# A change to a kernel

A Trainium2 kernel in raw Bass. Each change is traced through the code before it is run; then its result is given, and at the end why.

## The inputs

From the reference program:

~~~python
kernel_name = 'mk_gnn_ffn_d2_gnn_r8_2bf898'
~~~

The reference program's inputs, by name, type and shape:

~~~text
x: float32 [6250, 256]
src: int32 [106250]
dst: int32 [106250]
edge_attr_3: float32 [106250, 3]
L0_gnn_W: float32 [256, 256]
L0_gnn_a_src: float32 [8, 32]
L0_gnn_a_dst: float32 [8, 32]
L0_gnn_edge_W: float32 [256, 3]
L0_gnn_edge_b: float32 [256]
L0_gnn_bias: float32 [256]
L0_ffn_W_fx: float32 [256, 512]
L0_ffn_b_fx: float32 [512]
L0_ffn_W_x: float32 [256, 512]
L0_ffn_b_x: float32 [512]
L0_ffn_W_slice: float32 [64, 64]
L0_ffn_b_slice: float32 [64]
L0_ffn_W_q: float32 [64, 64]
L0_ffn_W_k: float32 [64, 64]
L0_ffn_W_v: float32 [64, 64]
L0_ffn_W_out: float32 [512, 256]
L0_ffn_b_out: float32 [256]
L0_ffn_temperature: float32 [1, 8, 1, 1]
L1_gnn_W_u: float32 [8, 256]
L1_gnn_b_u: float32 [8]
L1_gnn_W_v: float32 [8, 256]
L1_ffn_Wr: float32 [256, 8]
L1_ffn_br: float32 [8]
L1_ffn_ln_g: float32 [8, 256]
L1_ffn_ln_b: float32 [8, 256]
L1_ffn_W1: float32 [8, 256, 1024]
L1_ffn_b1: float32 [8, 1024]
L1_ffn_W2: float32 [8, 1024, 256]
L1_ffn_b2: float32 [8, 256]
~~~

## The kernel

This version passes the check below. Parts that the changes do not touch are left out, as marked.

~~~python
import numpy as np
import concourse.bass as bass
from concourse import mybir
from contextlib import ExitStack
F32 = mybir.dt.float32
BF16 = mybir.dt.bfloat16
I32 = mybir.dt.int32
ALU = mybir.AluOpType
ACT = mybir.ActivationFunctionType
AX = mybir.AxisListType.X
N = 6250
E = 106250
# ... lines 13 to 16 left out
NT = N // P
EP = E // P
Q = 128
QT = -(-N // Q)
NPAD = QT * Q
QL = N - (QT - 1) * Q
# ... lines 23 to 34 left out
X = 8
HID = 1024
MT = 106
# ... lines 38 to 43 left out
    def link(self, ins, wait=True):
# ... lines 45 to 48 left out
    def wait(self, n=None):
# ... lines 50 to 56 left out
def over(ap, axis, n):
    a = ap.unsqueeze(axis)
    shape = list(a.shape)
    shape[axis] = n
    return a.broadcast_to(shape)
def peeled(eng, n, body):
    body(0, True)
    with eng.Fori(1, n) as u:
        body(u, False)
class Mem:
    def __init__(self, nc, stack):
        self.nc, self.stack, self.sems = nc, stack, []
        stack.callback(self.clear)
    def clear(self):
        if self.sems:
            self.nc.clear_and_free_semaphores(self.sems)
            self.nc.all_engine_barrier()
    def sb(self, name, shape, dt=F32):
        return self.stack.enter_context(self.nc.sbuf_tensor(name, shape, dt))
    def ps(self, name, shape, dt=F32):
        return self.stack.enter_context(self.nc.psum_tensor(name, shape, dt))
    def sem(self, name):
        self.sems.append(self.nc.alloc_semaphore(name))
        return self.sems[-1]
class Norm:
# ... lines 82 to 87 left out
    def statistics(self, eng, v, x):
        n = self.unroll
        with eng.Fori(0, self.nt // n) as u:
# ... lines 91 to 111 left out
def sort_nodes(nc, K, ins, dr):
    with ExitStack() as stack:
        m = Mem(nc, stack)
# ... lines 115 to 117 left out
def prepare(nc, K, ins, dr, kept):
    with ExitStack() as stack:
        m = Mem(nc, stack)
# ... lines 121 to 133 left out
        R = 5
# ... lines 135 to 146 left out
        x_in = m.sem("p_x_in"); e_in = m.sem("p_e_in"); w_in = m.sem("p_w_in"); d_in = m.sem("p_d_in")
# ... lines 148 to 150 left out
        idx_ok = m.sem("p_idx_ok"); landed = [m.sem(f"p_landed{r}") for r in range(R)]
# ... lines 152 to 154 left out
        with nc.Block() as block:
            @block.sync
            def _(sp):
                sp.dma_start(dst0[:], ins["dst"].rearrange("(p e) -> p e", p=P)[:, 0:1], allow_slow_non_contiguous=True).then_inc(d_in, 16)
                sp.dma_start(x[:], ins["x"].rearrange("(p t) c -> p t c", t=NT)).then_inc(x_in, 16)
# ... lines 160 to 165 left out
                sp.dma_start(dr["rows0"][N:NPAD, :], zrow[:]).then_inc(misc_out, 16)
# ... lines 167 to 174 left out
            def _(pool):
# ... lines 176 to 207 left out
                def gather(u, r):
                    pool.wait_ge(idx_ok, u * R + (r + 1))
                    pool.sem_inc(pace, 1)
                    pool.indirect_dma_start(out=drow[:, r, :], out_offset=None, in_=dview,
                                            in_offset=bass.IndirectOffsetOnAxis(ap=idx[r][:, 0:1], axis=0)
                                            ).then_inc(landed[r], 16)
                with pool.Fori(0, NT // R) as u:
# ... lines 215 to 217 left out
            def _(dve):
# ... lines 219 to 221 left out
                dve.wait_ge(d_in, 16)
# ... lines 223 to 234 left out
                dve.wait_ge(x_in, 16)
# ... lines 236 to 243 left out
                for r in range(R):
                    v.tensor_copy(idx[r][:], blk_i[:, r:r + 1]).then_inc(idx_ok, 1)
                def count(u, r, more):
# ... lines 247 to 251 left out
                    if more:
                        v.tensor_copy(idx[r][:], blk_i[:, bass.ds(t + R, 1)]).then_inc(idx_ok, 1)
                    return last
                with dve.Fori(0, NT // R - 1) as u:
# ... lines 256 to 287 left out
def order(nc, K, dr, kept):
    with ExitStack() as stack:
        m = Mem(nc, stack)
        x, row, wx, RB = kept.x, kept.row, kept.wx, kept.RB
        rstd, nbias = kept.norm.rstd, kept.norm.nbias
        W = 2 * RB
# ... lines 294 to 308 left out
        R = 5
# ... lines 310 to 329 left out
        rows0 = dr["rows0"][0:N, :].rearrange("(p t) c -> p t c", t=NT)
        cols = [(a, min(a + 8, NT)) for a in range(0, NT, 8)]
        with nc.Block() as block:
            @block.sync
            def _(sp):
# ... lines 335 to 337 left out
                with sp.Fori(0, NT // W) as u:
                    for r in range(W):
                        sp.wait_ge(row_ok, W * u + (r + 1))
                        sp.dma_start(rows0[:, bass.ds(W * u + r, 1), :].rearrange("p a c -> p (a c)"), row[:, r % RB, :]).then_inc(row_out[r % RB], 16)
# ... lines 342 to 346 left out
                sp.dma_start(K["pt"][:], dr["noderec"].rearrange("(t q) c -> q t c", q=Q)).then_inc(pt_in, 16)
# ... lines 348 to 375 left out
            def _(pool):
                pool.iota(rec[:, :, 0], pattern=[[1, NT]], base=0, channel_multiplier=NT).then_inc(iota_ok, 1)
                def scatter(u, r):
                    pool.wait_ge(ready, u * R + (r + 1))
                    pool.sem_inc(pace, 1)
                    pool.indirect_dma_start(out=dr["noderec"], out_offset=bass.IndirectOffsetOnAxis(ap=idx[r][:, 0:1], axis=0),
                                            in_=srow[r][:], in_offset=None).then_inc(sent[r], 16)
                with pool.Fori(0, NT // R) as u:
# ... lines 384 to 386 left out
            def _(dve):
# ... lines 388 to 409 left out
                ch.link(v.reduce_sum(posf[:], rank[:], axis=AX))
# ... lines 411 to 421 left out
                v.tensor_copy(K["rp"][:], K["pt"][:, :, 1])
                v.tensor_copy(K["deg"][:], K["pt"][:, :, 2]).then_inc(deg_ok, 1)
                dve.wait_ge(dT_ok, 1)
                ch.link(v.reduce_max(dmax[:], pD[:], axis=AX))
# ... lines 426 to 434 left out
                v.tensor_copy(K["wt"][:, 0:QT], pC[:, 1, 0:QT])
                v.tensor_scalar(tail[:, 0:1], pC[:, 0, QT:QT + 1], 3.0, None, ALU.add)
                ch.link(v.tensor_scalar(tail[:, 2:3], pC[:, 1, QT:QT + 1], 4.0, None, ALU.add))
                v.tensor_scalar(tail[:, 1:2], tail[:, 0:1], 2, None, ALU.arith_shift_right)
                ch.link(v.tensor_scalar(K["wt"][:, QT + 1:QT + 2], tail[:, 2:3], 2, None, ALU.arith_shift_right))
                v.tensor_scalar(K["ct"][:, QT + 1:QT + 2], tail[:, 1:2], -2.0, None, ALU.add)
                v.tensor_scalar(K["wt"][:, QT:QT + 1], K["wt"][:, QT + 1:QT + 2], 4.0, None, ALU.mult)
                ch.link(v.tensor_scalar(K["ct"][:, QT:QT + 1], tail[:, 1:2], 4.0, None, ALU.mult))
                v.tensor_scalar(K["lt"][:], K["ct"][:, 1:QT + 1], -1.0, None, ALU.add)
            @block.tensor
            def _(pe):
                t_ = nc.tensor
                pe.wait_ge(hot_ok, 1)
                for j, (a, b) in enumerate(cols):
                    w = (b - a) * NB
                    h = hot[:, a:b, :].rearrange("p t b -> p (t b)")
                    if j:
                        pe.wait_ge(taken, j)
                    t_.matmul(pR[:, 0:w], K["tri"][0:P, 0:P], h, start=True, stop=True)
                    t_.matmul(pTt[:, 0:w], K["ones"][0:P, 0:P], h, start=True, stop=True).then_inc(mm_ok, 1)
                def turn(t, b):
                    pe.wait_ge(xn_ok, t + 1)
                    for k in range(2):
                        last = t_.transpose(pT[b][:, k, 0:P], xn[:, b, k * 128:(k + 1) * 128], K["ident"][0:P, 0:P])
                    last.then_inc(t_ok, 1)
                def product(t, b, early):
                    pe.wait_ge(xnT_ok, t + 1)
                    if not early:
                        pe.sem_inc(pace, 1)
                        pe.wait_ge(row_ok, t - 1)
                    for k in range(2):
                        last = t_.matmul(pH[b][:, 0:D + 2 * H], xnT[:, b, k, :], wx[:, k, :], start=(k == 0), stop=(k == 1))
                    last.then_inc(h_ok, 1)
                def group(u, first, last_group):
                    for r in range(W):
                        if r < W - 1 or not last_group:
                            turn(W * u + (r + 1), (r + 1) % 2)
                        product(W * u + r, r % 2, first and r < 2)
                turn(0, 0)
                paired(pe, NT // W, group)
                pe.wait_ge(deg_ok, 1)
                t_.transpose(pD[:], K["deg"][:], K["ident"][:]).then_inc(dT_ok, 1)
                pe.wait_ge(cnt_ok, 1)
                t_.matmul(pC[0:1, 0, 0:QT + 1], cf[:], K["tri"][0:QT, 0:QT + 1], start=True, stop=True)
# ... lines 479 to 485 stand in the diff
    widx = m.sb("x_widx", [Q, B], I32)
    y = m.sb("x_y", [Q, 1])
    last_e = m.sb("x_last_e", [Q, 1])
    back = m.sb("x_back", [Q, 1])
    left = m.sb("x_left", [Q, 1])
# ... lines 491 to 497 stand in the diff
    def of_tile(eng, t):
        return (eng.value_load(K["wt"][0:1, bass.ds(t, 1)], min_val=0, max_val=WMAX - 1),
                eng.value_load(K["wt"][0:1, bass.ds(t + 1, 1)], min_val=1, max_val=WMAX))
    with nc.Block() as block:
        @block.gpsimd
        def _(pool):
# ... lines 504 to 512 stand in the diff
                if not (isinstance(f, int) and f < B):
                    pool.wait_ge(put, 16 * (f - B + 1))
# ... lines 515 to 529 stand in the diff
            act.wait_ge(const_ok, 2)
            with act.Fori(0, QT) as t:
                lo, hi = of_tile(act, t)
                act.wait_ge(ych, lo + t + 1)
                act.sem_inc(pace, 1)
                s.activation(y[:], K["y0"][:, bass.ds(t, 1)], ACT.Relu).then_inc(ych, 1)
                with act.Fori(lo, hi) as f:
                    act.wait_ge(masked, f + 1)
                    act.sem_inc(pace, 1)
                    act.wait_ge(ych, f + t + 2)
                    act.sem_inc(pace, 1)
                    s.activation(widx[:, bass.ds(f % B, 1)], y[:], ACT.Identity, bias=last_e[:], scale=-1.0).then_inc(idx_ok, 1)
                    s.activation(y[:], y[:], ACT.Relu, bias=back[:]).then_inc(ych, 1)
        @block.vector
        def _(dve):
            v = nc.vector
            v.memset(left[:], 0.0).then_inc(och, 1)
            v.memset(mk[:], 0.0).then_inc(masked, B)
            with dve.Fori(0, QT) as t:
                lo, hi = of_tile(dve, t)
                dve.wait_ge(och, lo + t + 1)
                dve.sem_inc(pace, 1)
                v.tensor_copy(left[:], K["deg"][:, bass.ds(t, 1)])
                v.tensor_copy(dcur[:], K["ct"][0:1, bass.ds(t, 1)]).then_inc(och, 1)
                with dve.Fori(lo, hi) as f:
                    dve.wait_ge(och, t + f + 2)
                    dve.sem_inc(pace, 1)
                    dve.wait_ge(win_ok, f + 1)
                    dve.sem_inc(pace, 1)
                    v.tensor_copy(dest[:, bass.ds(f % B, 1)], dcur[:])
                    v.tensor_scalar(mk[:], K["iota64"][:, 0:WIN * C], left[:], float(N), ALU.is_ge, ALU.mult).then_inc(mch, 1)
                    v.tensor_scalar(dcur[:], dcur[:], float(WIN), None, ALU.add)
                    v.tensor_scalar(left[:], left[:], -float(WIN * C), None, ALU.add).then_inc(och, 1)
                    dve.wait_ge(mch, f + 1)
                    dve.sem_inc(pace, 1)
                    src = win[:, bass.ds(f % B, 1), :, 0].rearrange("p a e -> p (a e)")
                    v.tensor_tensor(src, src, mk[:], ALU.max).then_inc(masked, 1)
        @block.sync
        def _(sp):
            n = fourth(sp)
            def store(u, first):
                for b in range(B):
                    f = B * u + b
                    sp.wait_ge(win_in[b], 16 * u + 16)
                    sp.sem_inc(win_ok, 1)
                    sp.wait_ge(masked, f + B + 1)
                    sp.sem_inc(pace, 1)
                    to = sp.value_load(dest[0:1, b:b + 1], min_val=0, max_val=CMAX - WIN)
                    if not (first and b == 0):
                        sp.wait_ge(put, 16 * f)
                    sp.dma_start(dr["slots"][bass.ds(to, WIN), :, :].rearrange("a q c -> q a c"),
                                 win[:, b, :, :].rearrange("p (a e) c -> p a (e c)", a=WIN)).then_inc(put, 16)
            peeled(sp, n, store)
            sp.wait_ge(put, 16 * B * n)
            sp.sem_inc(pace, 1)
def graph(nc, K, ins, dr, layer):
    first_layer = layer == 0
    rows_d, xk = dr[f"rows{layer}"], K["x"]
    L = f"g{layer}_"
    MW = D + H
    with ExitStack() as stack:
        m = Mem(nc, stack)
# ... lines 592 to 598 stand in the diff
        msg = m.sb(L + "msg", [Q, 2, C, MW])
        al = m.sb(L + "al", [Q, 2, (C + 1) * H])
        dd = m.sb(L + "dd", [Q, 2, (C + 1) * H])
        cs = m.sb(L + "cs", [Q, 2, H])
        accs = m.sb(L + "accs", [Q, 2, MW])
        den = m.sb(L + "den", [Q, H])
        accf = m.sb(L + "accf", [Q, MW])
        pA = m.ps(L + "pA", [Q, 2, 512])
        pp = m.ps(L + "pp", [Q, 512])
        if first_layer:
            LW = HD + 2
            ew = m.sb(L + "ew", [128, C, D])
            prod = m.sb(L + "prod", [Q, 2, C * H, LW])
            recT = m.sb(L + "recT", [128, 2, Q])
            pE = m.ps(L + "pE", [Q, 2, C * D])
            pRT = m.ps(L + "pRT", [REC, 512])
        else:
            sdst = K["sdst"]
            fin = m.sb(L + "fin", [Q, D])
        S = lambda n: m.sem(L + n)
# ... lines 619 to 625 stand in the diff
        def bounds(eng, t):
            return (eng.value_load(K["ct"][0:1, bass.ds(t, 1)], min_val=0, max_val=CMAX - 2 * WIN),
                    eng.value_load(K["lt"][0:1, bass.ds(t, 1)], min_val=2, max_val=CMAX - WIN))
        def by_tile(eng, body, end):
            def tile(t, lo, last):
                body(t, lo, True, False, False)
                with eng.Fori(lo + 1, last) as i:
                    body(t, i, False, False, False)
                body(t, last, False, True, isinstance(t, int) and t == QT - 1)
                return last
            tile(0, 0, bounds(eng, 0)[1])
            with eng.Fori(1, QT - 1) as t:
                tile(t, *bounds(eng, t))
            end(tile(QT - 1, *bounds(eng, QT - 1)))
        with nc.Block() as block:
            @block.sync
            def _(sp):
                n2 = groups(sp, K)
                if first_layer:
                    sp.wait_ge(w_zero, 2)
                    for j in range(C):
                        sp.dma_start(ew[4 * j + 1:4 * j + 4, j, :], ins["L0_gnn_edge_WT"]).then_inc(w_in, 16)
                        sp.dma_start(ew[REC:REC + 1, j, :], ins["L0_gnn_edge_b"].unsqueeze(0)).then_inc(w_in, 16)
                def load(u, r):
                    sp.dma_start(recs[:, r, :], dr["slots"][bass.ds(4 * u + r, 1), :, :].rearrange("a q c -> (a q) c").bitcast(F32)).then_inc(rec_in[r], 16)
                def relay(u, r):
                    sp.wait_ge(rows_in[r], 16 * C * (u + 1))
                    sp.sem_inc(rows_ok, 1)
                for r in range(R):
                    load(0, r)
                with sp.Fori(0, n2 + (2 if first_layer else 1)) as u:
                    for r in range(R):
                        relay(u, r)
                        if first_layer:
                            sp.wait_ge(recT_ps, 4 * u + (r + 1))
                            sp.sem_inc(pace, 1)
                        load(u + 1, r)
                if first_layer:
                    for r in range(R):
                        sp.wait_ge(rec_in[r], 16 * (n2 + 3))
                        sp.sem_inc(pace, 1)
                else:
                    for r in range(R):
                        relay(n2 + 1, r)
# ... lines 670 to 682 stand in the diff
                            pool.wait_ge(msg_ok, 4 * (u - 1) + (r + 1))
                            pool.sem_inc(pace, 1)
                        for j in range(C):
                            pool.indirect_dma_start(out=rows[:, r, j, :], out_offset=None, in_=rows_d,
                                                    in_offset=bass.IndirectOffsetOnAxis(ap=recs[:, r, 4 * j:4 * j + 1].bitcast(I32), axis=0)
                                                    ).then_inc(rows_in[r], 16)
# ... lines 689 to 695 stand in the diff
                    gather(u, False)
            @block.tensor
            def _(pe):
                t_ = nc.tensor
                n2 = groups(pe, K)
                def transpose(u, r):
                    first = isinstance(u, int) and u == 0 and r == 0
                    u, r = u + r // R, r % R
                    pe.wait_ge(rec_in[r], 16 * u + 16)
                    if not first:
                        pe.sem_inc(pace, 1)
                        pe.wait_ge(recT_ok, 4 * u + r)
                    t_.transpose(pRT[:, 0:Q], recs[:, r, :], K["ident"][:]).then_inc(recT_ps, 1)
                def encode(i, b, early):
                    pe.wait_ge(recT_ok, i + 1)
                    if not early:
                        pe.sem_inc(pace, 1)
                        pe.wait_ge(enc_free, i - 1)
                    for c in range(0, C * D, 512):
                        last = t_.matmul(pE[:, b, c:c + 512], recT[:, b, :], ew[:].rearrange("p c d -> p (c d)")[:, c:c + 512], start=True, stop=True)
                    last.then_inc(enc_ok, 1)
                def aggregate(i, b, first):
                    pe.wait_ge(msg_ok, i + 1)
                    pe.sem_inc(pace, 1)
                    if not first:
                        pe.wait_ge(acc_ok, i)
                        pe.sem_inc(pace, 1)
                    for j in range(C):
                        t_.matmul(pA[:, b, 0:MW], K["ident"][:], msg[:, b, j, :], start=(j == 0), stop=False)
                    pe.wait_ge(acc_ok, i + 1)
                    t_.matmul(pA[:, b, 0:MW], K["ident"][:], accs[:, b, :], start=False, stop=True).then_inc(agg_ok, 1)
                def group(u, first):
                    for r in range(R):
                        i = 4 * u + r
                        if first_layer:
                            encode(i + 2, r % 2, False)
                            transpose(u, r + 3)
                        if not (first and r == 0):
                            aggregate(i - 1, (r - 1) % 2, first and r == 1)
                pe.wait_ge(w_zero, 3)
                t_.matmul(pA[:, 1, 0:MW], K["ident"][:], accs[:, 0, :], start=True, stop=True).then_inc(agg_ok, 1)
                if first_layer:
                    pe.wait_ge(w_in, 32 * C)
                    transpose(0, 0)
                    transpose(0, 1)
                    encode(0, 0, True)
                    transpose(0, 2)
                    encode(1, 1, True)
                peeled(pe, n2 + 2, group)
                aggregate(4 * n2 + 7, 1, False)
            @block.scalar
            def _(act):
                s = nc.scalar
                def record(i, b, early):
                    act.wait_ge(recT_ps, i + 1)
                    act.sem_inc(pace, 1)
                    if not early:
                        act.wait_ge(enc_ok, i - 1)
# ... lines 754 to 759 stand in the diff
                        act.wait_ge(dd_ok, i - 1)
                        act.sem_inc(pace, 1)
                    to = prod[:, bass.ds(i % 2, 1), :, :].rearrange("p a (c h) w -> p (a c) h w", h=H)
                    s.activation(to[:, :, :, HD], rows[:, bass.ds(i % R, 1), :, D:D + H].rearrange("p a c w -> p (a c) w"), ACT.Copy)
                    s.activation(to[:, :, :, HD + 1], over(row_of(dall[:, bass.ds(t, 1), D + H:RW]), 1, C), ACT.Copy).then_inc(lane_ok, 1)
                def body(t, i, opens, closes, ends):
                    start = isinstance(i, int) and i == 0
                    b2 = bass.ds(i % 2, 1)
                    act.wait_ge(dd_ok, i + 1)
                    act.sem_inc(pace, 1)
                    if not start:
                        act.wait_ge(agg_ok, i)
                        act.sem_inc(pace, 1)
                    d_ = row_of(dd[:, b2, :])
                    s.activation(by_chunk_head(msg[:, b2, :, :])[:, :, :, HD], d_[:, 0:C * H].rearrange("p (c h) -> p c h", h=H), ACT.Exp)
                    s.activation(pp[:, 0:C * H], d_[:, 0:C * H], ACT.Exp).then_inc(pp_ok, 1)
                    if not opens:
                        s.activation(row_of(cs[:, b2, :]), d_[:, C * H:], ACT.Exp).then_inc(cs_ok, 1)
                    if first_layer and not ends:
                        lanes(t + 1 if closes else t, i + 1, start)
                    if first_layer:
                        record(i + 3, bass.ds((i + 1) % 2, 1), False)
                    act.wait_ge(agg_ok, i + 1)
                    act.sem_inc(pace, 1)
                    of, to = row_of(pA[:, bass.ds((i + 1) % 2, 1), 0:MW]), row_of(accs[:, b2, :])
                    if opens:
                        s.activation(accf[:], of, ACT.Copy).then_inc(cs_ok, 1)
                        s.activation(to, of, ACT.Copy, scale=0.0).then_inc(acc_ok, 1)
                    else:
                        act.wait_ge(cs_ok, i + 1)
                        act.sem_inc(pace, 1)
                        of, to = by_head(of), by_head(to)
                        for h in range(H):
                            last = s.activation(to[:, h, :], of[:, h, :], ACT.Copy, scale=row_of(cs[:, b2, h:h + 1]))
                        last.then_inc(acc_ok, 1)
                if first_layer:
                    act.wait_ge(w_zero, 3)
                    record(0, 0, True)
                    record(1, 1, True)
                    record(2, 0, False)
                    lanes(0, 0, True)
                by_tile(act, body, lambda n: None)
            @block.vector
            def _(dve):
                v = nc.vector
                NL = 3
                v.memset(al[:], 0.0).then_inc(w_zero, 1)
                if first_layer:
                    v.memset(recT[:], 1.0)
                    v.memset(ew[:], 0.0).then_inc(w_zero, 1)
                v.memset(accs[:], 0.0).then_inc(w_zero, 1 if first_layer else 2)
# ... lines 811 to 816 stand in the diff
                    to = prod[:, b2, :, 0:HD].rearrange("p a (c h) w -> p (a c) h w", h=H)
                    v.scalar_tensor_tensor(to, row_of(pE[:, b2, :]).rearrange("p (c h w) -> p c h w", c=C, h=H), 0.0,
                                           over(by_head(row_of(dall[:, bass.ds(t, 1), 0:D])), 1, C), ALU.max, ALU.mult).then_inc(enc_free, 1)
                def messages(i):
                    b2, b4 = bass.ds(i % 2, 1), bass.ds(i % R, 1)
                    dve.wait_ge(pp_ok, i + 1)
                    dve.sem_inc(pace, 1)
                    if first_layer:
                        to, of, by = by_chunk_head(msg[:, b2, :, :])[:, :, :, 0:HD], by_chunk_head(rows[:, b4, :, 0:D]), over(heads(pp[:, 0:C * H]), 3, HD)
                    else:
                        chans = lambda ap: ap.rearrange("p a c (w h) -> p (a c) w h", h=H)
                        to, of, by = chans(msg[:, b2, :, 0:D]), chans(rows[:, b4, :, 0:D]), over(heads(pp[:, 0:C * H]), 2, HD)
                    v.tensor_tensor(to, of, by, ALU.mult).then_inc(msg_ok, 1)
                def finish(t, got):
                    fc = Chain(dve, fch, (2 if first_layer else 3) * t)
                    fc.link(v.tensor_scalar(den[:], by_head(got)[:, :, HD], 1e-10, None, ALU.max))
                    fc.link(v.reciprocal(den[:], den[:]))
                    if first_layer:
                        to = row_of(dall[:, bass.ds(t, 1), 0:D])
                        v.tensor_tensor(by_head(to), by_head(got)[:, :, 0:HD], over(den[:], 2, HD), ALU.mult)
                    else:
                        fc.link(v.tensor_tensor(heads(fin[:]), heads(got[:, 0:D]), over(den[:], 1, HD), ALU.mult))
                        to = row_of(xk[:, bass.ds(t, 1), :])
                        v.tensor_tensor(to, to, fin[:], ALU.add).then_inc(x_ok, 1)
                def body(t, i, opens, closes, ends):
                    start = isinstance(i, int) and i == 0
                    b2, o2 = bass.ds(i % 2, 1), bass.ds((i + 1) % 2, 1)
                    ch = Chain(dve, cch, i * NL)
                    alb = row_of(al[:, b2, :])
                    mnb = row_of(al[:, o2, C * H:])
                    sc = alb[:, 0:C * H]
                    if first_layer:
                        dve.wait_ge(enc_free, i + 1)
                        dve.sem_inc(pace, 1)
                        dve.wait_ge(lane_ok, i + 1)
                        dve.sem_inc(pace, 1)
                        ch.link(v.reduce_sum(sc, prod[:, b2, :, :].rearrange("p a g w -> p (a g) w"), axis=AX), wait=False)
                    else:
                        dve.wait_ge(rows_ok, i + 1)
                        dve.sem_inc(pace, 1)
                        ch.link(v.tensor_tensor(heads(sc), rows[:, bass.ds(i % R, 1), :, D:D + H].rearrange("p a c w -> p (a c) w"),
                                                over(row_of(sdst[:, bass.ds(t, 1), :]), 1, C), ALU.add), wait=False)
                    if not start:
                        messages(i - 1)
# ... lines 861 to 863 left out
                    ch.link(v.reduce_max(mnb, alb[:, 0:n * H].rearrange("p (c h) -> p h c", h=H), axis=AX))
                    v.tensor_tensor(heads(row_of(dd[:, b2, :])[:, 0:n * H]), heads(alb[:, 0:n * H]), over(mnb, 1, n), ALU.subtract).then_inc(dd_ok, 1)
                    assert ch.n == NL, ch.n
                    if first_layer and not ends:
                        products(t + 1 if closes else t, i + 1)
                    if closes and not (isinstance(t, int) and t == 0):
                        dve.wait_ge(cs_ok, i)
                        dve.sem_inc(pace, 1)
                        finish(t - 1, accf[:])
                def end(i):
                    messages(i)
                    dve.wait_ge(agg_ok, i + 2)
                    dve.sem_inc(pace, 1)
                    finish(QT - 1, row_of(pA[:, bass.ds(i % 2, 1), 0:MW]))
                if first_layer:
                    products(0, 0)
                by_tile(dve, body, end)
        if first_layer:
            with nc.Block() as block:
                @block.vector
                def _(dve):
                    dve.wait_ge(x_in, 16 * QT)
                    nc.vector.tensor_tensor(xk[:], xk[:], dall[:, :, 0:D], ALU.add).then_inc(x_ok, 1)
                    dve.wait_ge(x_ok, 1)
def paired(eng, n, body):
    body(0, True, False)
    with eng.Fori(1, n - 1) as u:
        body(u, False, False)
    body(n - 1, False, True)
def slice_ffn(nc, K, ins, dr):
    with ExitStack() as stack:
        m = Mem(nc, stack)
# ... lines 896 to 909 left out
        with ExitStack() as s2:
            m2 = Mem(nc, s2)
            T = lambda n: m2.sem("f0_" + n)
# ... lines 913 to 920 left out
            x_in = T("x_in"); w_in = T("w_in")
            bxb_ok = T("bxb_ok"); w_ok = T("w_ok"); vch = T("vch"); stats = T("stats"); sq = T("sq"); done = T("done")
            with nc.Block() as block:
                @block.sync
                def _(sp):
                    sp.dma_start(bias[:], ins["L0_gnn_bias"].unsqueeze(0).broadcast_to([Q, D])).then_inc(x_in, 16)
# ... lines 927 to 952 left out
                def _(dve):
                    v = nc.vector
                    ch = Chain(dve, vch)
                    dve.wait_ge(x_in, 16)
# ... lines 957 to 973 left out
        with ExitStack() as s2:
            m2 = Mem(nc, s2)
            T = lambda n: m2.sem("f1_" + n)
            XB, W = 6, 6
# ... lines 978 to 988 left out
            zeroed = T("zeroed"); z_out = T("z_out")
            one = T("one"); xn_ok = T("xn_ok"); t_ok = T("t_ok"); xnT_ok = T("xnT_ok"); lg_ok = T("lg_ok"); sub_ok = T("sub_ok")
            exp_ok = T("exp_ok"); sw_ok = T("sw_ok"); s_ok = T("s_ok"); swT_ok = T("swT_ok"); fch = T("fch"); bch = T("bch"); pace = T("pace"); tok = T("tok")
            g3 = lambda ap: ap.rearrange("p (h g) -> p h g", h=FH)
            with nc.Block() as block:
# ... lines 994 to 1005 left out
                def _(pe):
                    t_ = nc.tensor
                    def turn(u, r):
                        pe.wait_ge(xn_ok, W * u + (r + 1))
                        if not (isinstance(u, int) and u == 0 and r == 0):
# ... lines 1011 to 1023 left out
                    def group(u, first, last_group):
                        for r in range(W + 1 if last_group else W):
# ... lines 1026 to 1031 left out
                            q = QL if ends else Q
# ... lines 1033 to 1086 left out
                def _(dve):
                    v = nc.vector
                    v.memset(xn[:, :, D:D + 1], 1.0).then_inc(one, 1)
                    def front(u, r, early):
# ... lines 1091 to 1098 left out
                        ch.link(v.reduce_max(top[:, b, :], g3(lg[:, b, :]), axis=AX))
                        v.tensor_tensor(g3(lg[:, b, :]), g3(lg[:, b, :]), over(top[:, b, :], 2, G), ALU.subtract).then_inc(sub_ok, 1)
                    def back(u, r, early):
# ... lines 1102 to 1105 left out
                        ch.link(v.reduce_sum(den[:, b, :], g3(lg[:, b, :]), axis=AX))
# ... lines 1107 to 1121 left out
        with ExitStack() as s2:
            m2 = Mem(nc, s2)
            T = lambda n: m2.sem("f2_" + n)
# ... lines 1125 to 1141 left out
            toP = T("toP"); toV = T("toV"); vch = T("vch"); exp_in = T("exp_in"); exp_out = T("exp_out")
            g3 = lambda ap: ap.rearrange("p (h g) -> p h g", h=FH)
            hs = lambda h: slice(h * G, (h + 1) * G)
            with nc.Block() as block:
# ... lines 1146 to 1189 left out
                def _(dve):
# ... lines 1191 to 1208 left out
                    ch.link(v.reduce_max(red[:], g3(pq[:]), axis=AX))
                    v.tensor_tensor(g3(at[:]), g3(pq[:]), over(red[:], 2, G), ALU.subtract).then_inc(exp_in, 1)
                    dve.wait_ge(exp_out, 1)
                    ch.link(v.reduce_sum(red[:], g3(at[:]), axis=AX))
# ... lines 1213 to 1222 left out
        with ExitStack() as s2:
            m2 = Mem(nc, s2)
            T = lambda n: m2.sem("f3_" + n)
# ... lines 1226 to 1231 left out
            RB, W = 6, 6
# ... lines 1233 to 1236 left out
            w_in = T("w_in"); init = T("init"); swb_ok = T("swb_ok"); y_ok = T("y_ok"); y_used = T("y_used"); vch = T("vch"); pace = T("pace")
            stats = T("stats"); sq = T("sq"); rst = T("rst"); xn_ok = T("xn_ok"); t_ok = T("t_ok"); xnT_ok = T("xnT_ok"); u_ok = T("u_ok")
            row_ok = T("row_ok"); row_out = [T(f"row_out{j}") for j in range(RB)]; copied = T("copied")
            with nc.Block() as block:
# ... lines 1241 to 1248 left out
                def _(pool):
# ... lines 1250 to 1258 left out
                    with pool.Fori(1, NU) as u:
# ... lines 1260 to 1262 left out
                    for t in range(QT):
                        q = QL if t == QT - 1 else Q
                        pool.wait_ge(row_ok, t + 1)
                        pool.indirect_dma_start(out=dr["rows1"], out_offset=bass.IndirectOffsetOnAxis(ap=K["pt"][0:q, t, 0:1], axis=0),
                                                in_=row[0:q, t % RB, :], in_offset=None).then_inc(row_out[t % RB], 16)
# ... lines 1268 to 1270 left out
                def _(pe):
# ... lines 1272 to 1283 left out
                    with pe.Fori(1, NU) as u:
# ... lines 1285 to 1334 left out
                def _(dve):
# ... lines 1336 to 1346 left out
                    with dve.Fori(0, NU) as u:
# ... lines 1348 to 1373 left out
def experts(nc, K, ins, dr, out):
    with ExitStack() as stack:
        m = Mem(nc, stack)
# ... lines 1377 to 1381 left out
        with ExitStack() as s2:
            m2 = Mem(nc, s2)
            T = lambda n: m2.sem("e0_" + n)
            x3 = K["x"]
            xt = m2.sb("e0_xt", [Q, QT, D])
            R = 4
# ... lines 1388 to 1410 left out
            own = m2.sb("e0_own", [1, MT, X])
# ... lines 1412 to 1421 left out
            w_in = T("w_in"); x_out = T("x_out"); iotas = T("iotas")
            vch = T("vch"); stats1 = T("stats1"); sq1 = T("sq1"); rst1 = T("rst1"); stats2 = T("stats2"); sq2 = T("sq2"); rst2 = T("rst2")
            xt_ok = T("xt_ok"); t_ok = T("t_ok"); xtT_ok = T("xtT_ok"); g_ok = T("g_ok"); g_used = T("g_used"); pace = T("pace")
            both_ok = T("both_ok"); r_ok = T("r_ok"); e_in = T("e_in"); e_out = T("e_out"); row_ok = T("row_ok"); idx_ok = T("idx_ok")
            sent = [T(f"sent{r}") for r in range(R)]
            with nc.Block() as block:
# ... lines 1428 to 1435 left out
                def _(pe):
# ... lines 1437 to 1462 left out
                    t_.matmul(pR[:, F:F + X], K["tri"][0:QL, :], both[0:QL, QT - 1, :], start=True, stop=True)
                    t_.matmul(pC[:, 0:F], K["ones"][:], full, start=True, stop=True)
                    t_.matmul(pC[:, F:F + X], K["ones"][0:QL, :], both[0:QL, QT - 1, :], start=True, stop=True).then_inc(r_ok, 1)
# ... lines 1466 to 1509 left out
                def _(dve):
# ... lines 1511 to 1524 left out
                    with dve.Fori(0, NU) as u:
# ... lines 1526 to 1532 left out
                    for k in range(2):
                        ch.link(v.reduce_max(best[k][:], src[:], axis=AX))
# ... lines 1535 to 1548 left out
                    for k in range(2):
                        v.tensor_copy(goals[:, k, :, 0], K["pt"][:, :, 0])
# ... lines 1551 to 1559 left out
                    ch.link(v.reduce_sum(cnt[:], tot[:], axis=AX))
# ... lines 1561 to 1568 left out
                    for k in range(2):
                        ch.link(v.tensor_tensor(tmp[:], rank[:], hot[k][:], ALU.mult))
                        ch.link(v.reduce_sum(posf[:], tmp[:], axis=AX))
                        ch.link(v.tensor_copy(pos[k][:], posf[:]))
                    def index(u, r, first):
# ... lines 1574 to 1579 left out
                        v.tensor_copy(xrow[:, r, :, D:XW], goals[:, :, bass.ds(t, 1), :].rearrange("p k a c -> p k (a c)")).then_inc(idx_ok, 1)
# ... lines 1581 to 1585 left out
                    ch.link(v.tensor_tensor(own[:], over(iota_t[:], 2, X), over(ends[0:1, :], 1, MT), ALU.is_ge))
                    ch.link(v.reduce_sum(ownf[:], own[:], axis=AX))
# ... lines 1588 to 1593 left out
                def _(pool):
                    pool.iota(iota_e[:], pattern=[[1, X]], base=0, channel_multiplier=0, allow_small_or_imprecise_dtypes=True).then_inc(iotas, 1)
                    pool.iota(iota_t[:], pattern=[[1, MT]], base=0, channel_multiplier=0, allow_small_or_imprecise_dtypes=True).then_inc(iotas, 1)
                    for t in range(QT):
                        q = QL if t == QT - 1 else Q
                        pool.indirect_dma_start(out=dr["x3"], out_offset=bass.IndirectOffsetOnAxis(ap=K["pt"][0:q, t, 0:1], axis=0),
                                                in_=x3[0:q, t, :], in_offset=None).then_inc(x_out, 16)
                    def scatter(u, r, q):
                        pool.wait_ge(idx_ok, u * R + (r + 1))
# ... lines 1603 to 1605 left out
                        for k in range(2):
                            pool.indirect_dma_start(out=dr["xs"], out_offset=bass.IndirectOffsetOnAxis(ap=idx[r][k][0:q, 0:1], axis=0),
                                                    in_=xrow[0:q, r, k, :], in_offset=None).then_inc(sent[r], 16)
                    with pool.Fori(0, QT // R) as u:
                        for r in range(R):
                            scatter(u, r, Q)
                    scatter(QT // R, 0, QL)
# ... lines 1613 to 1615 left out
        with ExitStack() as s2:
            m2 = Mem(nc, s2)
            T = lambda n: m2.sem("e1_" + n)
# ... lines 1619 to 1634 left out
            w_in = T("w_in"); x_in = [T("x_in0"), T("x_in1")]; xT_ps = T("xT_ps"); xT_ok = T("xT_ok"); h_ok = T("h_ok"); g_ok = T("g_ok")
            hT_ps = T("hT_ps"); hT_ok = T("hT_ok"); y_ok = T("y_ok"); ys_ok = T("ys_ok"); y_out = T("y_out"); sch = T("sch"); pace = T("pace")
            goal_in = T("goal_in"); b_in = T("b_in"); hb_ok = T("hb_ok"); ab_in = T("ab_in")
            last_pair = lambda eng: eng.value_load(owner[0:1, MT:MT + 1], min_val=LEAST // 2 - 2, max_val=MT // 2 - 2) + 1
            def pairs_of_tiles(eng, n, body):
                body(0, True, False)
                with eng.Fori(1, n) as u:
                    body(u, False, False)
                body(n, False, True)
            with nc.Block() as block:
                @block.sync
                def _(sp):
                    def load(u, b):
                        sp.dma_start(xs[:, b, :], dr["xs"].rearrange("(t q) c -> t q c", q=Q)[bass.ds(2 * u + b, 1), :, 0:D].rearrange("a q c -> (a q) c")).then_inc(x_in[b], 16)
# ... lines 1649 to 1653 left out
                    def step(u, first):
                        for b in range(2):
                            sp.wait_ge(xT_ps, 2 * u + (b + 1))
                            sp.sem_inc(pace, 1)
                            load(u + 1, b)
                    peeled(sp, n, step)
                @block.gpsimd
                def _(pool):
                    n = last_pair(pool)
                    pool.dma_start(goal[:], dr["xs"][:, D:XW].rearrange("(t q) o -> q t o", q=Q), allow_slow_non_contiguous=True).then_inc(goal_in, 16)
                    def add(u, first):
                        for b in range(2):
# ... lines 1666 to 1671 left out
                            pool.indirect_dma_start(out=dr["x3"], out_offset=bass.IndirectOffsetOnAxis(ap=goal_b[b][:, 0:1], axis=0),
                                                    in_=ys[:, b, :], in_offset=None, compute_op=ALU.add).then_inc(y_out, 16)
# ... lines 1674 to 1677 left out
                def _(pe):
# ... lines 1679 to 1681 left out
                    def rows_turn(u, b):
                        t = 2 * u + b
                        pe.wait_ge(x_in[b], 16 * u + 16)
                        if not (isinstance(t, int) and t == 0):
# ... lines 1686 to 1690 left out
                    def hidden(t, b, e):
                        pe.wait_ge(xT_ok, t + 1)
                        if not (isinstance(t, int) and t == 0):
# ... lines 1694 to 1700 left out
                    def units_turn(t, b):
                        pe.wait_ge(g_ok, t + 1)
                        if not (isinstance(t, int) and t == 0):
# ... lines 1704 to 1708 left out
                    def outputs(t, b, e):
                        pe.wait_ge(hT_ok, t + 1)
                        if not (isinstance(t, int) and t < 2):
# ... lines 1712 to 1734 left out
                def _(act):
# ... lines 1736 to 1741 left out
                    def affine(t, b):
                        e = act.value_load(owner[0:1, bass.ds(t, 1)], min_val=0, max_val=X - 1)
                        act.wait_ge(xT_ps, t + 1)
                        if not (isinstance(t, int) and t < 2):
# ... lines 1746 to 1765 left out
                def _(dve):
# ... lines 1767 to 1771 left out
                    def biased(t, b):
                        e = expert(t)
                        dve.wait_ge(h_ok, t + 1)
                        if not (isinstance(t, int) and t < 2):
# ... lines 1776 to 1800 left out
        with ExitStack() as s2:
            m2 = Mem(nc, s2)
            o_out = m2.sem("e2_o_out")
            B, W = 6, 6144
            part = lambda ap, g: ap[g * (W // B):(g + 1) * (W // B), :].rearrange("(p t) c -> p (t c)", p=128)
            with nc.Block() as block:
                @block.sync
                def _(sp):
                    for g in range(0, B, 2):
                        sp.dma_start(part(out, g), part(dr["x3"], g)).then_inc(o_out, 16)
                    sp.dma_start(out[W:N, :], dr["x3"][W:N, :]).then_inc(o_out, 16)
                    sp.wait_ge(o_out, 16 * (B + 1))
                @block.scalar
                def _(act):
                    for g in range(1, B, 2):
                        act.dma_start(part(out, g), part(dr["x3"], g)).then_inc(o_out, 16)
                    act.wait_ge(o_out, 16 * (B + 1))
def layouts(inputs):
    T = np.ascontiguousarray
    return {
        "L0_gnn_WT": T(np.asarray(inputs["L0_gnn_W"]).T),
        "L0_gnn_edge_WT": T(np.asarray(inputs["L0_gnn_edge_W"]).T),
        "L1_gnn_WuT": T(np.asarray(inputs["L1_gnn_W_u"]).T),
        "L1_gnn_WvT": T(np.asarray(inputs["L1_gnn_W_v"]).T),
        "L0_ffn_WxT": T(np.asarray(inputs["L0_ffn_W_x"]).T),
    }
def program(nc, ins, out):
    with ExitStack() as stack:
        m = Mem(nc, stack)
        K = {"ident": m.sb("k_ident", [128, 128]), "tri": m.sb("k_tri", [128, 128]), "ones": m.sb("k_ones", [128, 128]),
             "iota64": m.sb("k_iota64", [128, NB]), "padrec": m.sb("k_padrec", [NPAD - N, 4], I32), "pt": m.sb("k_pt", [Q, QT, 4], I32), "rp": m.sb("k_rp", [Q, QT]),
# ... lines 1832 to 1835 left out
        dr = {"rows0": scratch("rows0", (NPAD, RW)), "rows1": scratch("rows1", (NPAD, RW)),
# ... lines 1837 to 1865 left out
~~~

## The check

Each version is built for the chip and then run in the instruction-level simulator with its race detector on. The run must end, and the outputs must be finite and agree with the reference within bounds. A version can fail by a data race, a semaphore race, a deadlock, NaN or inf, wrong values, a read of memory that it has not written, or a refusal by the build. The simulator fills memory that was never written with NaN and refuses most reads of bytes that still belong to an earlier tile. The race detector takes semaphore waits and drains, with what follows from them, as order. Queue order serves between TensorE's matmuls and transposes, except in the row-tile case below; on another engine it does not order a compute instruction's write after an earlier compute instruction's read, whatever the distance. It also counts as data races, when nothing orders them, two engines on one PSUM bank and 32-partition quadrant, reads included; two matmuls from different row tiles of one tiling mode into one bank and quadrant; and two Pool instructions in which different Q7 cores both read or both write the same 16 partitions, the cores being counted from each operand's start partition. A wait on an engine's compute instruction covers its earlier compute instructions. Most reads of SBUF or PSUM bytes last written under another tensor's name are refused, padding included.

## Change 1, to the kernel above

~~~diff
--- before.py
+++ after.py
@@ -479,7 +479,7 @@
                 t_.matmul(pC[0:1, 1, 0:QT + 1], wf[:], K["tri"][0:QT, 0:QT + 1], start=True, stop=True).then_inc(pre_ok, 1)
 def groups(eng, K):
     return eng.value_load(K["ct"][0:1, QT + 1:QT + 2], min_val=1, max_val=CMAX // 4 - 4)
-def windows(nc, K, dr, m, dall):
+def windows(nc, K, dr, m):
     T = lambda n: m.sem("x_" + n)
     B = 4
     win = m.sb("x_win", [Q, B, WIN * C, 4], I32)
@@ -491,7 +491,7 @@
     mk = m.sb("x_mk", [Q, WIN * C])
     dcur = m.sb("x_dcur", [1, 1], I32)
     dest = m.sb("x_dest", [1, B], I32)
-    const_ok = T("const_ok"); d_in = T("d_in"); idx_ok = T("idx_ok"); win_in = [T(f"win_in{b}") for b in range(B)]; win_ok = T("win_ok")
+    const_ok = T("const_ok"); idx_ok = T("idx_ok"); win_in = [T(f"win_in{b}") for b in range(B)]; win_ok = T("win_ok")
     masked = T("masked"); put = T("put"); pace = T("pace"); och = T("och"); mch = T("mch"); ych = T("ych")
     LATE = (QT - 1) // B
     fourth = lambda eng: eng.value_load(K["wt"][0:1, QT + 1:QT + 2], min_val=LATE + 1, max_val=WMAX // B)
@@ -504,9 +504,6 @@
             pool.memset(last_e[:], float(E - 1)).then_inc(const_ok, 1)
             pool.memset(back[:], -float(WIN * C)).then_inc(const_ok, 1)
             pool.memset(y[:], 0.0).then_inc(ych, 1)
-            def own_rows(t):
-                pool.indirect_dma_start(out=dall[:, t, :], out_offset=None, in_=dr["rows0"],
-                                        in_offset=bass.IndirectOffsetOnAxis(ap=K["pt"][:, t, 0:1], axis=0)).then_inc(d_in, 16)
             def edges(f, b):
                 pool.wait_ge(idx_ok, f + 1)
                 pool.sem_inc(pace, 1)
@@ -515,15 +512,11 @@
                     pool.sem_inc(pace, 1)
                 pool.indirect_dma_start(out=win[:, b, :, :].rearrange("p e c -> p (e c)"), out_offset=None, in_=dr["rec"],
                                         in_offset=bass.IndirectOffsetOnAxis(ap=widx[:, b:b + 1], axis=0)).then_inc(win_in[b], 16)
-            for t in range(B * LATE):
-                own_rows(t)
-                edges(t, t % B)
-            for t in range(B * LATE, QT):
-                own_rows(t)
-            with pool.Fori(LATE, fourth(pool)) as u:
+            for b in range(B):
+                edges(b, b)
+            with pool.Fori(1, fourth(pool)) as u:
                 for b in range(B):
                     edges(B * u + b, b)
-            pool.wait_ge(d_in, 16 * QT)
         @block.scalar
         def _(act):
             s = nc.scalar
@@ -592,7 +585,7 @@
         if first_layer:
             dall = m.sb(L + "dall", [Q, QT, RW])
             with ExitStack() as s2:
-                windows(nc, K, dr, Mem(nc, s2), dall)
+                windows(nc, K, dr, Mem(nc, s2))
         R = 4
         recs = m.sb(L + "recs", [Q, R, REC])
         rows = m.sb(L + "rows", [Q, R, C, RW])
@@ -619,7 +612,7 @@
         rec_in = [S(f"rec_in{r}") for r in range(R)]; rows_in = [S(f"rows_in{r}") for r in range(R)]
         rows_ok = S("rows_ok"); w_in = S("w_in"); w_zero = S("w_zero"); pace = S("pace"); cch = S("cch"); fch = S("fch")
         recT_ps = S("recT_ps"); recT_ok = S("recT_ok"); enc_ok = S("enc_ok"); enc_free = S("enc_free"); lane_ok = S("lane_ok")
-        dd_ok = S("dd_ok"); pp_ok = S("pp_ok"); cs_ok = S("cs_ok"); msg_ok = S("msg_ok"); acc_ok = S("acc_ok"); agg_ok = S("agg_ok"); x_in = S("x_in"); x_zero = S("x_zero"); x_ok = S("x_ok")
+        dd_ok = S("dd_ok"); pp_ok = S("pp_ok"); cs_ok = S("cs_ok"); msg_ok = S("msg_ok"); acc_ok = S("acc_ok"); agg_ok = S("agg_ok"); x_in = S("x_in"); x_zero = S("x_zero"); d_in = S("d_in"); x_ok = S("x_ok")
         row_of = lambda ap: ap.rearrange("p a h -> p (a h)")
         by_head = lambda ap: ap.rearrange("p (h w) -> p h w" if first_layer else "p (w h) -> p h w", h=H)
         by_chunk_head = lambda ap: ap.rearrange("p a c (h w) -> p (a c) h w" if first_layer else "p a c (w h) -> p (a c) h w", h=H)
@@ -670,13 +663,19 @@
             @block.gpsimd
             def _(pool):
                 n2 = groups(pool, K)
+                def own_rows(t):
+                    pool.indirect_dma_start(out=dall[:, t, :], out_offset=None, in_=rows_d,
+                                            in_offset=bass.IndirectOffsetOnAxis(ap=K["pt"][:, t, 0:1], axis=0)).then_inc(d_in, 16)
                 def own(t, q):
                     pool.indirect_dma_start(out=xk[0:q, t, :], out_offset=None, in_=ins["x"],
                                             in_offset=bass.IndirectOffsetOnAxis(ap=K["pt"][0:q, t, 0:1], axis=0)).then_inc(x_in, 16)
                 def gather(u, first):
                     for r in range(R):
-                        if first_layer and isinstance(u, int) and 4 * u + r < QT:
-                            own(4 * u + r, QL if 4 * u + r == QT - 1 else Q)
+                        f = 4 * u + r if first_layer and isinstance(u, int) else 2 * QT
+                        if f < QT:
+                            own_rows(f)
+                        elif f < 2 * QT:
+                            own(f - QT, QL if f == 2 * QT - 1 else Q)
                         pool.wait_ge(rec_in[r], 16 * u + 16)
                         pool.sem_inc(pace, 1)
                         if not first:
@@ -689,7 +688,7 @@
                 if first_layer:
                     nc.gpsimd.memset(xk[:, QT - 1, :], 0.0).then_inc(x_zero, 1)
                     pool.wait_ge(x_zero, 1)
-                ahead = -(-QT // 4) if first_layer else 1
+                ahead = -(-2 * QT // 4) if first_layer else 1
                 for u in range(ahead):
                     gather(u, u == 0)
                 with pool.Fori(ahead, n2 + 2) as u:
@@ -754,6 +753,8 @@
                         act.sem_inc(pace, 1)
                     s.activation(row_of(recT[0:REC, b, :]) if not isinstance(b, int) else recT[0:REC, b, :], pRT[:, 0:Q], ACT.Copy).then_inc(recT_ok, 1)
                 def lanes(t, i, early):
+                    act.wait_ge(d_in, 16 * (t + 1))
+                    act.sem_inc(pace, 1)
                     act.wait_ge(rows_ok, i + 1)
                     act.sem_inc(pace, 1)
                     if not early:
@@ -811,6 +812,8 @@
                 dve.wait_ge(w_zero, 3)
                 heads = lambda ap: ap.rearrange("p (c h) -> p c h", h=H)
                 def products(t, i):
+                    dve.wait_ge(d_in, 16 * (t + 1))
+                    dve.sem_inc(pace, 1)
                     dve.wait_ge(enc_ok, i + 1)
                     dve.sem_inc(pace, 1)
                     b2 = bass.ds(i % 2, 1)
~~~

### Trace

1. Hunks, in order.
   - `windows` loses the parameter `dall`.
   - Its semaphore `d_in` goes.
   - `own_rows` goes from its Pool block.
   - The Pool loop there becomes `for b in range(B): edges(b, b)`, then `pool.Fori(1, fourth(pool))`; `pool.wait_ge(d_in, 16 * QT)` goes.
   - The call in `graph` loses `dall`.
   - `graph` gains the semaphore `d_in`.
   - Pool in `graph` gains `own_rows(t)`, which writes `dall[:, t, :]` from `rows_d`; `own` shifts to slots QT..2QT-1.
   - `ahead` becomes ceil(2*QT/4).
   - `lanes` (Activation) and `products` (Vector) each gain a wait for `d_in` at `16 * (t + 1)`.

2. Constants: N = 6250 and Q = 128 give QT = 49, NPAD = 6272, QL = 106, and B = 4 gives LATE = 12. The old `ahead` was 13 and the new one is 25.

3. Do the windows still visit every f once? Formerly f = 0..47 was unrolled, then the Fori ran from u = 12. Now f = 0..3 is unrolled, and u = 1 gives f = 4..7. The first four skip the `put` wait because `isinstance(f, int) and f < B` holds. At u = 1, b = 0, the wait is `put` >= 16*(4-4+1) = 16, the store of window 0, which used the same buffer. A middle trip f = 50 waits for 16*47 and writes buffer 2. The end `fourth(pool)` is as before and at least 13, so the loop is never empty. The sequence is unchanged.

4. What did the removed wait protect? It held Pool inside the windows block until all 49 row gathers had landed. Its target was the full total, 784, so no subset of increments could satisfy it early. With `dall` no longer written in that block, nothing there needs it. Every printed reader of `dall` now has to rest on the new waits.

5. Are the new operands legal and written? `own_rows` names all 128 indices `K["pt"][:, t, 0:1]`, the same operand as before. `rows_d` is `rows0` when the layer is 0, of NPAD = 6272 rows, whose pad rows are stored by `dr["rows0"][N:NPAD, :]`. It runs only when `first_layer`, since otherwise f = 2*QT = 98 and both branches fail. `dall` exists in that case. Both sides are DRAM or SBUF, and the indirect DMA is issued from Pool.

6. Are all own rows issued? Gathers u = 0..24 with r = 0..3 give f = 0..99. f = 0..48 call `own_rows`, f = 49..97 call `own(0)`..`own(48)`, with QL at f = 97, and f = 98, 99 call neither. So `d_in` totals 784, and `x_in` still totals 16*49. Could the unrolled part outrun the work? D = 256 follows from the two 128-wide transposes, and `pE` holds C*D per half. The line defining C is left out; the eight banks (pA two, pp one, pRT one, pE four) fit C = 4. Then at least 106250/512, about 208, chunks are needed, so n2 is near 50 or above and n2 + 2 exceeds 25.

7. Can the waits deadlock? `bounds` gives each later tile several chunks, with the last chunk of tile 0 at least 2, so the first chunk i of tile t satisfies i >= t. `own_rows(t)` is issued before the gathers of chunk t. Pool before chunk f waits only for `msg_ok` of chunk f-4. `products(t + 1, i + 1)` needs an issue no later than that of chunk i+1, and `messages(i - 1)` has already run in that body. No cycle results.

8. Is `d_in` met by the right increments? Pool's trips at u = 0 are `own_rows(0)`, wait `rec_in[0]`, C gathers, `own_rows(1)`, wait `rec_in[1]`, C gathers, and so on to `own_rows(3)`. The `rec_in` waits concern the sync queue's record loads. For `first`, the `msg_ok` wait is skipped. Nothing on Pool waits for `d_in` or for the end of an own-rows DMA, so up to four of them are in flight together, all raising `d_in`.

9. The first consumer on Activation is `lanes(0, 0, True)`: `act.wait_ge(d_in, 16 * (t + 1))` is >= 16. The Trainium skill, on why a DMA increments its semaphore by 16, says the sixteen engines finish independently, each posting its own +1, and that with two DMAs sharing a semaphore a wait for the earlier one can be satisfied by early completions of the later one; it asks for one semaphore per in-flight slot. Here 15 increments of `own_rows(0)` plus one of `own_rows(1)` reach 16 while part of `dall[:, 0, :]` is missing. The Vector wait in `products(0, 0)` has the same flaw.

10. Does another wait order them? `lanes` next waits for `rows_ok >= 1`, which follows `rows_in[0] >= 16 * C`. Those gathers are issued after `own_rows(0)` on the same queue, and issue order might seem to serve. The skill's page on DMA says two DMAs on one engine and queue are not ordered in their writes, though it calls the semaphore write strongly ordered. In any case `rows_in[0]` is another semaphore and does not stop `own_rows(1)` from adding to `d_in` before the wait at 16 is passed. The ambiguity of the wait remains.

11. Middle trip: for t = 20, the target is 336. Pool may be up to four chunks ahead, and `own_rows` advances one tile per chunk while tiles take several chunks. Last trip: t = 48, target 784, the full total, is unambiguous. By contrast the printed repeated slots use one semaphore each (`rows_in[r]`, `rec_in[r]`, `win_in[b]`), and `put` is kept to one in flight by `sp.wait_ge(put, 16 * f)`. `x_in` is awaited only at 16*49.

12. Other hazards. `finish(t - 1, ...)` writes `dall[:, t-1, 0:D]` on Vector after `products` for that tile has read it, on one engine and with chained waits between. `lanes` reads only columns D+H and up, so it does not overlap. The final add reads all of `dall` after the 784 wait. `xk` is still covered by `x_in` at the total and `x_zero`. These close.

13. Weighing: the loops, counts and operands hold. The partial waits on the shared `d_in` do not: increments of several unordered DMAs can meet the very first one. A read of half-landed `dall` would be its consequence, so the semaphore fault comes first. The forecast is a semaphore race on `d_in`, at the first `lanes` or `products`.

Verdict before the run: it fails with a semaphore race (chance of passing: 10 in 100).

### Result

The version failed with a semaphore race.

~~~text
SemaphoreRace: Pool (I-2110) increments semaphore 127:g0_d_in from 16 to 32 and is not ordered after DVE (I-6014)'s wait for it >= 16, which can be met by Pool (I-2093) (incremented it to 16) and also by this update: on hardware the wait may pass after either.
~~~

## Trying a fix

Step 9 found this: I-2093 is `own_rows(0)`, I-2110 `own_rows(1)`, and I-6014 the Vector wait in `products(0, 0)`. Each `own_rows(t)` must follow the earlier ones' landing. Pool can wait there; a semaphore per slot would need choosing by the loop register `t`.

~~~diff
--- before.py
+++ after.py
@@ -665,4 +665,6 @@
                 n2 = groups(pool, K)
                 def own_rows(t):
+                    if t:
+                        pool.wait_ge(d_in, 16 * t)
                     pool.indirect_dma_start(out=dall[:, t, :], out_offset=None, in_=rows_d,
                                             in_offset=bass.IndirectOffsetOnAxis(ap=K["pt"][:, t, 0:1], axis=0)).then_inc(d_in, 16)
~~~

Before `own_rows(t)` Pool waits for 16 * t, the full total issued so far, so each later increment is ordered after those that the Activation and Vector waits counted. The same line covers all 48 later gathers. Pool waits only for a transfer already issued, so no cycle arises, and the total stays 784. The remaining risk is a fault hidden so far, in the longer unrolled part or the left-out lines; it weighs little. Chance of passing: 88 in 100.

The patched version passed the check.

The pass confirms that Pool's wait orders each increment of `d_in` after those already counted, and that no deadlock or wrong value lay behind the fault; the patched version was not run on a chip. It cures the fault. It gives up overlap: own-row gathers no longer run beside each other, and Pool's edge-row gathers behind the wait are held too. Another place is a relay on the sync queue with rotated semaphores, unproven here. The try's "must follow the earlier ones' landing" is stricter than the rule: an increment ordered after the waits that did not count it is safe too.

## Why change 1 failed

The deciding rule is in the message and in the Trainium skill on DMA completion: an intermediate total over several gathers in flight identifies none of them. Among DMA increments, one that a wait did not count is safe only when it is ordered after that wait or after the increments that it counted. Before the change `d_in` was shared too, but awaited only at the full `16 * QT`.

A chip would be exposed: `products(0, 0)` then waits only for `enc_ok`, which does not cover the gather, and could read part of `dall` before it lands. That is not run.

The trace in hindsight. The forecast was right. Steps 8 and 9 decided it, and step 9 names the Vector wait that the message reports.

Step 8, "up to four of them are in flight together", is false. `own_rows(4)` stands before the `msg_ok` wait of its own trip, so `own_rows(0)` to `own_rows(4)`, five, can be in flight.

Step 7, Pool "waits only for `msg_ok` of chunk f-4", is false: it also waits `rec_in[r]` for `16 * u + 16`.

Step 6 took C = 4 from a bank count, since its line is left out. The doubt of step 10 concerns `lanes`, while the message names the Vector wait, so the first result does not settle it.

Step 12, "reads all of `dall`", is false: the final add reads only `dall[:, :, 0:D]`. The patched version ended within bounds, which bears out the absence of a cycle in step 7, there with one more wait on Pool.

To carry over. Where a DMA semaphore is awaited at partial totals, as when these replace one wait at the full total, check whether a later DMA can raise the same semaphore before each wait passes, unless it is issued only after the earlier ones have landed. If semaphores are rotated, check also that something orders each reuse after the wait on its previous use, or after the increments that this wait counted.
